# A change to a kernel

A Trainium2 kernel in raw Bass. Each change is traced through the code before it is run; then its result is given, and at the end why.

## The inputs

From the reference program:

~~~python
kernel_name = 'mk_xattn_ffn_d1_seqx_r4_51f25f'
~~~

The reference program's inputs, by name, type and shape:

~~~text
x: float32 [4, 512, 512]
itok_BxS_13_99985: int32 [4, 512]
ctx_2048: float32 [4, 512, 512]
L0_ffn_router_w: float32 [8, 512]
L0_ffn_wg: float32 [8, 512, 512]
L0_ffn_wu: float32 [8, 512, 512]
L0_ffn_wd: float32 [8, 512, 512]
~~~

## The kernel

This version passes the check below. Parts that the changes do not touch are left out, as marked.

~~~python
from contextlib import ExitStack
import concourse.bass as bass
from concourse import mybir
ALU = mybir.AluOpType
ACT = mybir.ActivationFunctionType
X = mybir.AxisListType.X
F32 = mybir.dt.float32
F32R = mybir.dt.float32r
BF16 = mybir.dt.bfloat16
F16 = mybir.dt.float16
I16 = mybir.dt.int16
I32 = mybir.dt.int32
U32 = mybir.dt.uint32
P = 128
N = 2048
D = 512
K = D // P
TILES = N // P
E1, E2 = 4, 8
B1 = TILES + E1 - 1
B2 = TILES + E2 - 1
# ... lines 22 to 24 left out
QMAX = 127.0
CAP = N + P
FILLER_BLOCK = E2 * CAP
SCRATCH_ROWS = FILLER_BLOCK + P
# ... lines 29 to 34 stand in the diff
DVE_COLS = 512
# ... lines 36 to 48 stand in the diff
EXTRA_CUTS = (0, 704, 1376, 2048)
SCALE_PIECES = len(EXTRA_CUTS) - 1
FIRST_PIECE = (3, 11)
EXTRA_SUMS = {FIRST_PIECE[i] + j: (i, j) for i in range(2) for j in range(SUM_PIECES)}
# ... lines 53 to 56 left out
def moe_program(nc, x_in, tokens_in, ctx_in, router_in, weights_in, out):
    with ExitStack() as whole:
        stack = [whole]
        def sb(name, shape, dt):
            return stack[-1].enter_context(nc.sbuf_tensor(name, shape, dt))
        def sem(name):
            return whole.enter_context(nc.semaphore(name))
        x1_rows = nc.dram_tensor("x1_rows", [SCRATCH_ROWS, ROW], F32).ap()
        bank = [whole.enter_context(nc.psum_tensor(f"bank{i}", [P, D], F32)) for i in range(8)]
# ... lines 66 to 72 left out
        row = [sb(f"row{i}", [P, ROW], F32) for i in range(ROWS)]
        squares = sb("squares", [P, D], F32)
        x1T = sb("x1T", [P, D], F32)
        filler = sb("filler", [P, ROW], F32)
        ident = sb("ident", [P, P], F32)
        ident16 = sb("ident16", [P, P], BF16)
        before = sb("before", [P, P], F32)
# ... lines 80 to 85 left out
        iota = sb("iota", [P, P], F32)
# ... lines 87 to 89 left out
        token1 = sb("token1", [P, TILES], F32)
# ... lines 91 to 95 left out
        earlier = sb("earlier", [P, E1 * TILES], F32)
# ... lines 97 to 119 left out
        ln2 = [sb(f"ln2_{i}", [P, 5], F32) for i in range(2)]
# ... lines 121 to 126 left out
        ebase16 = sb("ebase16", [P, E2], BF16)
        early_full = sb("early_full", [P, E2], I32)
        expert_block = sb("expert_block", [P, E2], F32)
# ... lines 130 to 132 left out
        taken_full_ends = sb("taken_full_ends", [P, 3 * E2], I32)
        late_first = sb("late_first", [P, RUNS], F32)
        early_reached, late_reached = sb("early_reached", [P, E2 + 2], F32), sb("late_reached", [P, RUNS + 2], F32)
        early_delta, late_delta = sb("early_delta", [P, E2 + 2], F32), sb("late_delta", [P, RUNS + 2], F32)
        expert_step = sb("expert_step", [P, RUNS], F32)
        in_run = [sb(f"in_run{i}", [P, RUNS], F32) for i in range(2)]
        picked = [sb(f"picked{i}", [P, RUNS + 2], F32) for i in range(2)]
# ... lines 140 to 150 stand in the diff
        fac = [sb(f"fac{i}", [P, 3], F32) for i in range(2)]
        with ExitStack() as inner:
            stack.append(inner)
            h = sb("h", [P, D], F32)
# ... lines 155 to 180 left out
        def cols_of(slots, col, n=1):
            if slots[0] < EARLY:
                tile, first = staged[slots[0] // 3], slots[0] % 3
            else:
                tile, first = late_rows, slots[0] - EARLY
            if len(slots) == 1:
                return tile[:, first * ROW + col:first * ROW + col + n]
            three = tile[:, first * ROW:(first + len(slots)) * ROW].rearrange("p (s c) -> p s c", c=ROW)
            return three[:, :, col:col + n]
        hT_ps, pT_ps, x1T_ps, y_ps = bank[0], bank[1], bank[2], bank[3]
        a_ps = [bank[4], bank[5]]
        counts_ps, mean_ps, logits_ps = bank[6][:, 0:E2], bank[6], bank[7]
        tT_ps = bank[0][:, 0:D // 2].bitcast(BF16)
# ... lines 194 to 200 stand in the diff
        iota_read, part_made = sem("iota_read"), sem("part_made")
        consts_ready = sem("consts_ready")
        ctx_in_sem = [sem(f"ctx_in{e}") for e in range(E1)]
        ctx_hi_ready, ctx_lo_ready = sem("ctx_hi_ready"), sem("ctx_lo_ready")
        router_sum_ready, router_mean_ready, centred = (
            sem(n) for n in ("router_sum_ready", "router_mean_ready", "centred"))
        sorting, sort_pe, placing = sem("sorting"), sem("sort_pe"), sem("placing")
        hot_ready, pool_hot_ready = sem("hot_ready"), sem("pool_hot_ready")
        flagged, blocks_hot_ready, pool_hi_ready = sem("flagged"), sem("blocks_hot_ready"), sem("pool_hi_ready")
        table_read, sorted1, experts1_ready, tables1_ready, gathering = (
            sem(n) for n in ("table_read", "sorted1", "experts1_ready", "tables1_ready", "gathering"))
        staged_in = [sem(f"staged_in{i}") for i in range(2)]
        staged_early_in = [sem(f"staged_early_in{i}") for i in range(2)]
        abs_ready, mean_ready, w_mean_ready, w_scale_ready = (
            sem(n) for n in ("abs_ready", "mean_ready", "w_mean_ready", "w_scale_ready"))
        dve_part, act_part, cut_ready = sem("dve_part"), sem("act_part"), sem("cut_ready")
        extra_in, extra_abs_ready, extra_total_ready, extra_mean_ready, extra_scale_ready, extra_part = (
            sem(n) for n in ("extra_in", "extra_abs_ready", "extra_total_ready", "extra_mean_ready", "extra_scale_ready",
                             "extra_part"))
        x_in_sem = [sem(f"x_in{i}") for i in range(RING)]
        stats_ready, moments_ready, var_ready, rstd1_ready = (
            sem(n) for n in ("stats_ready", "moments_ready", "var_ready", "rstd1_ready"))
        h_ready, hT_ready, hT_hi_ready, hT_lo_ready = (sem(n) for n in ("h_ready", "hT_ready", "hT_hi_ready", "hT_lo_ready"))
        a_ready, sil_ready, p_ready = (sem(n) for n in ("a_ready", "sil_ready", "p_ready"))
        pT_ready, pT_hi_ready, pT_lo_ready = (sem(n) for n in ("pT_ready", "pT_hi_ready", "pT_lo_ready"))
        y_ready, x1_ready, mean2_ready, norm2 = (sem(n) for n in ("y_ready", "x1_ready", "mean2_ready", "norm2"))
        squares_ready, largest_ready = sem("squares_ready"), sem("largest_ready")
        x1T_ready, x1T_copied, logits_ready = (sem(n) for n in ("x1T_ready", "x1T_copied", "logits_ready"))
        best_ready, choice_ready, onehot_ready = sem("best_ready"), sem("choice_ready"), sem("onehot_ready")
# ... lines 230 to 240 stand in the diff
            sem(n) for n in ("prod_ready", "amax_ready", "inv_ready", "r_scale_ready", "out_scale_ready"))
        r8_ready, rT_ps_ready, rT_ready = (sem(n) for n in ("r8_ready", "rT_ps_ready", "rT_ready"))
        d_ready, out_ready, out_done = sem("d_ready"), sem("out_ready"), sem("out_done")
        POOL_TILES = 3
        def landed(b):
# ... lines 246 to 251 stand in the diff
            sp.dma_start(token_ids[:, :], tokens_in).then_inc(token_in, 16)
            sp.dma_start(router[:, :], router_in).then_inc(router_landed, 16)
            def load_context(e):
                sp.dma_start(ctx_raw[e], ctx_in[e]).then_inc(ctx_in_sem[e], 16)
            def load_weights(i):
                if i in (2, 3):
                    sp.dma_start(staged_of(i), weights_in[ORDER[i]]).then_inc(staged_early_in[i - 2], 16)
                    return
                if i >= 4:
                    last = i - 4 if i < 6 else i - 2
                    sp.wait_ge(dve_part, last + 1)
                    sp.wait_ge(act_part, last + 1)
                sp.dma_start(staged_of(i), weights_in[ORDER[i]]).then_inc(staged_in[i % 2], 16)
# ... lines 265 to 268 left out
            sp.wait_ge(gathering, 2)
            load_context(2)
            load_weights(2)
            load_weights(3)
            load_context(3)
            for i in range(4, len(ORDER)):
                load_weights(i)
# ... lines 276 to 281 stand in the diff
                if i == FIRST_PIECE[1] + ABOVE + 1:
                    sp.wait_ge(extra_part, SCALE_PIECES)
                    sp.dma_start(extra, weights_in[EXTRA[1]]).then_inc(extra_in, 16)
            def load(s):
                first = sp.value_load(base[s >= EARLY][s:s + 1, 0:1], min_val=0, max_val=SCRATCH_ROWS - P)
                sp.dma_start(cols_of([s], 0, ROW), x1_rows[bass.ds(first, P)]).then_inc(x1_in[s], 16)
            sp.wait_ge(slots_ready, 1)
            for b in range(EARLY_AFTER - ROWS + 1, EARLY_AFTER + 1):
                sp.wait_ge(row_out[b % ROWS], landed(b))
            for s in range(EARLY):
                if s % 3 == 0:
# ... lines 293 to 315 stand in the diff
            pool.iota(iota_i[:, :], [[1, P]], base=0, channel_multiplier=0).then_inc(made, 1)
            pool.iota(token1_i[:, :], [[P, TILES]], base=1, channel_multiplier=1).then_inc(made, 1)
            pool.memset(ones_wide, 1.0).then_inc(made, 1)
            pool.memset(before[:, :], 0.0).then_inc(made, 1)
            pool.memset(ones[:, :], 1.0).then_inc(made, 1)
            pool.wait_ge(made, 4)
            pool.affine_select(before[:, :], before[:, :], [[-1, P]], ALU.is_ge, 1.0, base=0,
                               channel_multiplier=1).then_inc(made, 1)
            pool.memset(ident[:, :], 0.0).then_inc(made, 1)
            pool.wait_ge(made, 7)
            pool.affine_select(ident[:, :], ident[:, :], [[-1, P]], ALU.not_equal, 1.0, base=0,
                               channel_multiplier=1).then_inc(made, 1)
            pool.memset(half_powers[:, :], -0.5).then_inc(made, 1)
            pool.memset(minus_one[:, :], -1.0).then_inc(made, 1)
            pool.memset(expert_step[:, :], 1.0).then_inc(made, 1)
            pool.memset(filler[:, :], 1.0).then_inc(made, 1)
            pool.wait_ge(made, 11)
            pool.memset(expert_step[:, 0:1], 0.0).then_inc(made, 1)
            pool.memset(expert_step[:, E2:E2 + 1], 1.0 - E2).then_inc(made, 1)
            pool.memset(expert_step[:, 2 * E2:], 0.0).then_inc(made, 1)
            pool.memset(early_first[:, 0:1], 0.0).then_inc(made, 1)
            pool.memset(late_first[:, 0:1], float(EARLY)).then_inc(made, 1)
            for runs, reached, delta in ((E2, early_reached, early_delta), (RUNS, late_reached, late_delta)):
# ... lines 339 to 346 stand in the diff
            pool.wait_ge(iota_read, 1)
            pool.memset(part_of_block, 1.0 / P).then_inc(part_made, 1)
            pool.wait_ge(placing, 1)
            wide = [P, TILES, B1]
# ... lines 351 to 379 left out
            def quantising(b):
                deviation_of(b)
                steps_of(b)
            def deviation_of(b):
                if not 0 <= b < B1:
                    return
                s, r = ln2[b % 2], row[b % ROWS]
                pool.wait_ge(squares_ready, b + 1)
# ... lines 388 to 393 stand in the diff
                pool.wait_ge(norm2, 7 * b + 1)
                pool.wait_ge(largest_ready, b + 1)
                pool.tensor_tensor(r[:, RSTD:INV + 1], s[:, 2:4], half_powers[:, :], ALU.pow).then_inc(norm2, 1)
# ... lines 397 to 404 stand in the diff
                pool.tensor_scalar(r[:, CUBE:CUBE + 1], s[:, 4:5], s[:, 4:5], s[:, 4:5],
                                   ALU.mult, ALU.mult).then_inc(norm2, 1)
            def place(b):
                if not 0 <= b < B1:
                    return
                if b >= ROWS:
                    pool.wait_ge(row_out[b % ROWS], landed(b - ROWS))
# ... lines 412 to 414 left out
            def store(b):
                if not 0 <= b < B1:
                    return
                pool.wait_ge(store_at_ready, b + 1)
                pool.wait_ge(norm2, 7 * b + 7)
                pool.indirect_dma_start(x1_rows, bass.IndirectOffsetOnAxis(ap=store_at[b % ROWS][:, :], axis=0),
                                        row[b % ROWS][:, :], None, bounds_check=SCRATCH_ROWS - 1, oob_is_err=False)\
                    .then_inc(row_out[b % ROWS], 16)
# ... lines 423 to 446 left out
            def factors_of(group):
                slots = list(GROUPS[group])
                few = slice(slots[0], slots[-1] + 1)
                late = slots[0] >= EARLY
                first, n = (EARLY, B2 - EARLY) if late else (0, EARLY)
                gu, gud = (by_slot[late][:, i * n + slots[0] - first:i * n + slots[-1] + 1 - first, None] for i in (0, 1))
# ... lines 453 to 479 stand in the diff
                    output_scale(u - 1)
                if 0 <= u - 4 < B2:
                    scatter(u - 4)
                for group in range(1, len(GROUPS)):
                    if u == GROUPS[group][0] - 1:
                        factors_of(group)
            pool.wait_ge(out_done, 16 * B2)
        @block.scalar
        def _(act):
# ... lines 489 to 536 left out
            def square(b):
# ... lines 538 to 542 left out
                nc.scalar.activation(squares[:, :], row[b % ROWS][:, 0:D], ACT.Square,
                                     bias=row[b % ROWS][:, NEG:NEG + 1],
                                     accum_out=ln2[b % 2][:, 1:2]).then_inc(squares_ready, 1)
# ... lines 546 to 595 left out
            def copy_by_slot(late):
                act.wait_ge(blocks_ready, late + 1)
                nc.scalar.activation(by_slot[late][:, :], by_slot_ps[late], ACT.Copy).then_inc(by_slot_ready, 1)
# ... lines 599 to 647 left out
            relu_square(1)
            quantise_prod(0)
            evict_tT(3)
            for u in range(2, STEPS):
# ... lines 652 to 658 stand in the diff
        @block.vector
        def _(dve):
            chain = sem("chain")
            count = [0]
# ... lines 663 to 666 left out
            dve.wait_ge(made, 2)
# ... lines 668 to 673 left out
            for e in range(1, E1):
                last = dve.tensor_scalar(at_least[:, e * TILES:(e + 1) * TILES], token_ids[:, :],
# ... lines 676 to 682 left out
            dve.wait_ge(made, 3)
            dve.tensor_tensor_scan(scan[:, :], ones_wide, member[:, :], 0.0, ALU.mult, ALU.add)
            link(dve.tensor_reduce(per_expert, m3, X, ALU.add))
            link(dve.tensor_tensor(earlier[:, :], scan[:, :], member[:, :], ALU.subtract))
            dve.sem_inc(sorting, 1)
            dve.wait_ge(router_landed, 16)
            dve.tensor_reduce(router_sum[:, :], router[:, :].rearrange("p (k e) -> p e k", k=K), X,
                              ALU.add).then_inc(router_sum_ready, 1)
# ... lines 691 to 697 stand in the diff
            link(dve.tensor_scalar(blocks, count_ps, 1.0 / P, 0.5 - 0.5 / P, ALU.max, ALU.add))
            link(dve.tensor_tensor(excess, blocks, count_ps, ALU.subtract))
            link(dve.tensor_tensor_scan(excess_sum, ones[:, 0:E1], excess, 0.0, ALU.mult, ALU.add))
            link(dve.tensor_tensor(lift, excess_sum, excess, ALU.subtract))
            wide = [P, E1, TILES]
            rank3 = bank[7][:, 0:E1 * TILES].rearrange("p (e t) -> p e t", e=E1)
# ... lines 704 to 711 left out
            wide = [P, TILES, B1]
            dve.tensor_tensor(block_hot, iota[:, None, 0:B1].to_broadcast(wide),
                              place_block[:, :, None].to_broadcast(wide), ALU.is_equal).then_inc(flagged, 1)
# ... lines 715 to 722 left out
            dve.tensor_scalar(gather1[:, :], table_ps, -1.0, 0.0, ALU.add, ALU.max).then_inc(sorted1, 1)
            wide = [P, B1, E1 - 1]
            started13 = started1[:, :].rearrange("p (b e) -> p b e", b=B1)
            link(dve.tensor_tensor(started13, iota[:, 0:B1, None].to_broadcast(wide),
                                   small[:, 4:5, 1:].to_broadcast(wide), ALU.is_ge))
            link(dve.tensor_reduce(expert1_f[:, :], started13, X, ALU.add))
            dve.tensor_copy(expert1[:, :], expert1_f[:, :]).then_inc(experts1_ready, 1)
            dve.tensor_scalar(pad1[:, :], table_ps, 0.0, BEYOND, ALU.is_equal, ALU.mult).then_inc(tables1_ready, 1)
# ... lines 731 to 737 stand in the diff
            dve.tensor_tensor(router3, router3, router_sum[:, None, :].to_broadcast([P, K, E2]),
                              ALU.subtract).then_inc(centred, 1)
            def low_half(e, part):
                first = part * K * D // 2
                cols = slice(e * K * D + first, e * K * D + first + K * D // 2)
                if part == 0:
                    dve.wait_ge(*((ctx_hi_ready, e + 1) if e < 2 else (pool_hi_ready, e - 1)))
                ins = dve.tensor_tensor(ctx_lo[:, cols], ctx_raw[e][:, first:first + K * D // 2],
# ... lines 746 to 753 left out
            def scale_of(i):
                m = ORDER[i]
                dve.wait_ge(w_mean_ready, i + 1)
                dve.reciprocal(w_scale[:, m:m + 1], w_mean[:, m:m + 1]).then_inc(w_scale_ready, 1)
# ... lines 758 to 771 left out
            def extra_total(x, i):
                dve.wait_ge(extra_abs_ready, SUM_PIECES * (x + 1))
                dve.tensor_reduce(abs_sum[:, 2 * i + 1:2 * i + 2], extra_sum[:, SUM_PIECES * x:SUM_PIECES * (x + 1)],
                                  X, ALU.add).then_inc(extra_total_ready, 1)
# ... lines 776 to 779 left out
            def extra_scale(x):
                m = EXTRA[x]
                dve.wait_ge(extra_mean_ready, x + 1)
                dve.reciprocal(w_scale[:, m:m + 1], w_mean[:, m:m + 1]).then_inc(extra_scale_ready, 1)
# ... lines 784 to 830 left out
            def residual(b):
# ... lines 832 to 834 left out
                if b >= 2:
                    dve.wait_ge(norm2, 7 * (b - 1))
                if b >= ROWS:
                    dve.wait_ge(row_out[b % ROWS], landed(b - ROWS))
                dve.scalar_tensor_tensor(row[b % ROWS][:, 0:D], y_ps[:, :], 1.0, x[b % RING], ALU.mult,
                                         ALU.add, accum_out=ln2[b % 2][:, 0:1]).then_inc(x1_ready, 1)
# ... lines 841 to 846 left out
            def largest(b):
# ... lines 848 to 850 left out
                dve.tensor_scalar(squares[:, :], squares[:, :], 0.0, 1e-37, ALU.max, ALU.max,
                                  accum_out=ln2[b % 2][:, 3:4]).then_inc(largest_ready, 1)
# ... lines 853 to 878 left out
            def next_link(ins):
                count[0] += 1
                ins.then_inc(chain, 1)
            def after_links():
                dve.wait_ge(chain, count[0])
            def slot_tables(late, runs, reached, first, delta):
                one, pick = in_run[late], picked[late]
                after_links()
# ... lines 887 to 904 stand in the diff
                after_links()
                dve.tensor_tensor_reduce(picked[late][:, 0:runs], one[:, 0:runs], gu_mean[:, 0:runs], 1.0, 0.0,
# ... lines 907 to 916 stand in the diff
            def early_slots():
                dve.wait_ge(counted, EARLY_AFTER + 1)
                next_link(dve.tensor_scalar(early_full[:, :], counts_ps, 1.0 / P, 0.5 / P - 0.5, ALU.mult, ALU.add))
                after_links()
                dve.sem_inc(counts_read, 1)
                dve.tensor_tensor(early_delta[:, 1:E2], expert_block[:, 1:], early_full[:, 0:E2 - 1], ALU.subtract)
# ... lines 923 to 932 left out
                next_link(dve.tensor_tensor(taken_full_ends[:, 0:E2], early_left[:, :], early_capped[:, 0:E2],
                                            ALU.subtract))
                yield
                after_links()
                next_link(dve.tensor_scalar(late_delta[:, 0:1], taken_full_ends[:, 0:1], -1.0 - EARLY, None, ALU.add))
                yield
# ... lines 939 to 945 stand in the diff
                after_links()
                dve.sem_inc(counts_read, 1)
                next_link(dve.tensor_tensor_scan(late_first[:, 1:], at[:, E2:], at[:, 0:2 * E2], float(EARLY),
                                                 ALU.add, ALU.subtract))
                dve.tensor_tensor(late_delta[:, 1:2 * E2], at[:, 1:2 * E2], at[:, E2:3 * E2 - 1], ALU.subtract)
                dve.tensor_scalar(late_delta[:, 2 * E2:RUNS], at[:, 3 * E2 - 1:], -1.0, float(FILLER_BLOCK // P),
# ... lines 952 to 955 left out
            def mean_products():
                means = w_mean[:, :].rearrange("p (e k) -> p k e", k=3)
                wide = [P, 2, E2]
                gu, gud = (m[:, 0:2 * E2].rearrange("p (r e) -> p r e", r=2) for m in (gu_mean, gud_mean))
# ... lines 960 to 971 left out
            def quantise(b):
                if not 0 <= b < B2:
                    return
                dve.wait_ge(x1_in[b], 16)
                if b >= 2:
                    dve.wait_ge(tT_ready, b - 1)
                else:
                    dve.wait_ge(hT_ready, B1)
                dve.tensor_scalar(t8[b % 2][:, :], cols_of([b], 0, D), cols_of([b], NEG), cols_of([b], SCALE),
                                  ALU.add, ALU.mult).then_inc(t8_ready, 1)
            def product_of(b):
                if not 0 <= b < B2:
                    return
                dve.wait_ge(u_ready, b + 1)
                dve.wait_ge(relu2_ready, b + 1)
                if b >= 2:
                    dve.wait_ge(r8_ready, b - 1)
                dve.tensor_tensor(prod[b % 2][:, :], u_ps[b % 2][:, :], relu2[:, :], ALU.mult)\
                    .then_inc(prod_ready, 1)
            def largest_product(b):
                if not 0 <= b < B2:
                    return
                dve.wait_ge(prod_ready, b + 1)
                if b >= 2:
                    dve.wait_ge(out_scale_ready, b - 1)
                f = fac[b % 2]
                dve.tensor_reduce(f[:, 0:1], prod[b % 2][:, :], X, ALU.max,
                                  apply_absolute_value=True).then_inc(amax_ready, 1)
            def product_scale(b):
                if not 0 <= b < B2:
                    return
# ... lines 1003 to 1012 stand in the diff
                dve.wait_ge(d_ready, b + 1)
                dve.wait_ge(out_scale_ready, b + 1)
                dve.scalar_tensor_tensor(cols_of([b], 0, D), down_bank(b)[:, :], out_scale[:, b:b + 1],
                                         cols_of([b], 0, D), ALU.mult, ALU.add).then_inc(out_ready, 1)
# ... lines 1017 to 1127 left out
            top_logits(B1 - 1)
            choice(B1 - 1)
            one_hot(B1 - 1)
            quantise(2)
# ... lines 1132 to 1156 stand in the diff
            pe.wait_ge(made, 6)
            pe.wait_ge(sorting, 1)
            width = E1 * TILES
            pe.matmul(bank[7][:, 0:width], before[:, :], member[:, :], start=True, stop=False)
            pe.matmul(bank[7][:, 0:width], ones[:, :], earlier[:, :], start=False, stop=True)
# ... lines 1162 to 1167 left out
            for i in range(TILES - POOL_TILES):
# ... lines 1169 to 1173 left out
                last = pe.matmul(bank[6][:, 0:B1], row_hot[:, POOL_TILES + i, :], block_hot[:, POOL_TILES + i, :],
                                 start=(i == 0), stop=(i == TILES - POOL_TILES - 1))
            last.then_inc(sort_pe, 1)
            pe.wait_ge(table_read, 1)
            pe.wait_ge(consts_ready, 1)
            pe.matmul(counts_ps, ones16[:, :], ebase16[:, :], start=True, stop=True)
            def transpose1(ps, src):
                for k in range(K):
                    last = pe.transpose(ps[:, k * P:(k + 1) * P], src[:, k * P:(k + 1) * P], ident[:, :])
                return last
            def product1(ps, hi, lo, e, b=None):
                pairs = [(hi, ctx_hi), (hi, ctx_lo), (lo, ctx_hi)]
                for n, (left, right) in enumerate(pairs):
# ... lines 1187 to 1192 left out
                    for k in range(K):
                        last = pe.matmul(ps[:, :], left[:, k * P:(k + 1) * P],
# ... lines 1195 to 1247 left out
            def transpose_x1(b):
# ... lines 1249 to 1253 left out
                transpose1(x1T_ps, row[b % ROWS]).then_inc(x1T_ready, 1)
            def logits(b):
# ... lines 1256 to 1260 left out
                for k in range(K):
                    last = pe.matmul(logits_ps[:, 0:E2], x1T[:, k * P:(k + 1) * P],
                                     router[:, k * E2:(k + 1) * E2], start=(k == 0), stop=(k == K - 1))
                last.then_inc(logits_ready, 1)
# ... lines 1265 to 1278 left out
            def transpose2(ps, src):
                for k in range(K):
                    last = pe.transpose(ps[:, k * P:(k + 1) * P], src[:, k * P:(k + 1) * P].bitcast(BF16),
                                        ident16[:, :])
                return last
            def product2(ps, left, e, kind):
                for k in range(K):
                    last = pe.matmul(ps[:, :], left[:, k * P:(k + 1) * P],
# ... lines 1287 to 1290 left out
            def load_ffn_expert(b):
                if not 0 <= b < B2:
                    return
                if b in (0, EARLY):
                    pe.wait_ge(experts2_ready, 1 if b < EARLY else 2)
                ffn_expert[b] = pe.value_load(expert2[b >= EARLY][b:b + 1, 0:1], min_val=0, max_val=E2 - 1)
            def spread_means(late):
                if late:
                    pe.wait_ge(counts_read, 2)
# ... lines 1300 to 1306 stand in the diff
                    return
                pe.wait_ge(t8_ready, b + 1)
                if b >= 1:
                    pe.wait_ge(qT_ready, b)
                else:
                    pe.wait_ge(hT_lo_ready, B1)
                transpose2(tT_ps, t8[b % 2]).then_inc(tT_ready, 1)
            def gate_product(b):
                if not 0 <= b < B2:
                    return
                pe.wait_ge(qT_ready, b + 1)
# ... lines 1318 to 1322 left out
                if b == 1:
                    pe.wait_ge(by_slot_ready, 1)
# ... lines 1325 to 1344 left out
            def down_product(b):
                if not 0 <= b < B2:
                    return
                pe.wait_ge(rT_ready, b + 1)
# ... lines 1349 to 1362 stand in the diff
                    pe.matmul(bank[3][:, :], iota16[:, :], iota16[:, None, :].to_broadcast([P, K, P]),
                              start=True, stop=True)
            sum_mean(0)
# ... lines 1366 to 1417 left out
            load_ffn_expert(3)
            transpose_r(0)
            for u in range(3, B2):
# ... lines 1421 to 1433 stand in the diff
def kernel(x, itok_BxS_13_99985, ctx_2048, L0_ffn_router_w, L0_ffn_wg, L0_ffn_wu, L0_ffn_wd):
    import numpy as np
    import concourse.bacc as bacc
# ... lines 1437 to 1456 left out
~~~

## The check

Each version is built for the chip and then run in the instruction-level simulator with its race detector on. The run must end, and the outputs must be finite and agree with the reference within bounds. A version can fail by a data race, a semaphore race, a deadlock, NaN or inf, wrong values, a read of memory that it has not written, or a refusal by the build. The simulator fills memory that was never written with NaN and refuses most reads of bytes that still belong to an earlier tile. The race detector takes semaphore waits and drains, with what follows from them, as order. Queue order serves between TensorE's matmuls and transposes, except in the row-tile case below; on another engine it does not order a compute instruction's write after an earlier compute instruction's read, whatever the distance. It also counts as data races, when nothing orders them, two engines on one PSUM bank and 32-partition quadrant, reads included; two matmuls from different row tiles of one tiling mode into one bank and quadrant; and two Pool instructions in which different Q7 cores both read or both write the same 16 partitions, the cores being counted from each operand's start partition. A wait on an engine's compute instruction covers its earlier compute instructions. Most reads of SBUF or PSUM bytes last written under another tensor's name are refused, padding included.

## Change 1, to the kernel above

~~~diff
--- before.py
+++ after.py
@@ -29,6 +29,7 @@
 ROW = D + 8
 RSTD, INV, SCALE, NEG, TOKEN, CUBE = range(D, D + 6)
 BEYOND = 1.0e9
+MASKED = 1 << 20
 EARLY, EARLY_AFTER = 5, 14
 FULL = 9
 RUNS = 2 * E2 + 1
@@ -36,13 +37,11 @@
 RING, ROWS = 5, 3
 WARM_UP = (4, 5, 4)
 TICKS, STEPS = B1 + 1, B2 + 5
-SIZES = 3
 GROUPS = [range(0, 3), range(3, EARLY), range(EARLY, FULL), range(9, 11), range(11, 15), range(15, 19), range(19, B2)]
 EXTRA = (21, 22)
 ORDER = [m for m in range(MATS) if m not in EXTRA]
 ABOVE = 2
 assert len(ORDER) == TICKS + ABOVE
-FIRST_FILLS = 2
 X_MATRIX = 19
 X_USERS = range(RING - 1, B1, RING)
 SUM_PIECES = 4
@@ -140,11 +139,13 @@
         slot_block = [sb(f"slot_block{i}", [P, 2], F32) for i in range(2)]
         base = [sb(f"base{i}", [P, 1], I32) for i in range(2)]
         expert2 = [sb(f"expert2_{i}", [P, 1], I32) for i in range(2)]
-        bound = sb("bound", [P, E2], I32)
+        run_last = sb("run_last", [P, RUNS], F32)
+        begins = sb("begins", [P, 1], F32)
         gu_mean, gud_mean = sb("gu_mean", [P, RUNS], F32), sb("gud_mean", [P, RUNS], F32)
-        slot_means = [sb(f"slot_means{i}", [P, 2], F32) for i in range(2)]
-        spread = sb("spread", [P, 2 * B2], F32)
-        by_slot = [sb("by_slot0", [P, 2 * EARLY], F32), sb("by_slot1", [P, 2 * (B2 - EARLY)], F32)]
+        slot_means = [sb("slot_means0", [P, 2], F32), sb("slot_means1", [P, 3], F32)]
+        spread = sb("spread", [P, 3 * (B2 - EARLY)], F32)
+        by_slot = [sb("by_slot0", [P, 2 * EARLY], F32), sb("by_slot1", [P, 3 * (B2 - EARLY)], F32)]
+        masked, late_token = sb("masked", [P, B2 - EARLY], I32), sb("late_token", [P, B2 - EARLY], I32)
         cap_scale, down_size = sb("cap_scale", [P, B2], F32), sb("down_size", [P, B2], F32)
         least_max = sb("least_max", [P, B2], F32)
         out_scale = sb("out_scale", [P, B2], F32)
@@ -194,7 +195,7 @@
         g_ps, u_ps = [bank[4], bank[3]], [bank[1], bank[2]]
         rT_ps, d_ps = bank[7][:, 0:D // 2].bitcast(BF16), [bank[5], bank[6]]
         router_ps = bank[4][:, 0:E2]
-        by_slot_ps = [bank[3][:, 0:2 * EARLY], bank[6][:, 256:256 + 2 * (B2 - EARLY)]]
+        by_slot_ps = [bank[3][:, 0:2 * EARLY], bank[0][:, 256:256 + 3 * (B2 - EARLY)]]
         def down_bank(b):
             return {B2 - 2: u_ps[1], B2 - 1: g_ps[1]}.get(b, d_ps[b % 2])
         made, token_in, router_landed = sem("made"), sem("token_in"), sem("router_landed")
@@ -230,11 +231,11 @@
         ranked, index_ready, counted, counts_read = (sem(n) for n in ("ranked", "index_ready", "counted", "counts_read"))
         store_at_ready = sem("store_at_ready")
         row_out = [sem(f"row_out{i}") for i in range(ROWS)]
-        filler_out, bound_ready, filled = sem("filler_out"), sem("bound_ready"), sem("filled")
+        filler_out, masked_ready, late_token_ready = (sem(n) for n in ("filler_out", "masked_ready", "late_token_ready"))
         slots_ready, experts2_ready, blocks_ready = (sem(n) for n in ("slots_ready", "experts2_ready", "blocks_ready"))
         spread_ready, by_slot_ready = sem("spread_ready"), sem("by_slot_ready")
         x1_in = [sem(f"x1_in{s}") for s in range(B2)]
-        sizes = sem("sizes")
+        first_sizes, sizes = sem("first_sizes"), sem("sizes")
         t8_ready, tT_ready, qT_ready = (sem(n) for n in ("t8_ready", "tT_ready", "qT_ready"))
         g_ready, u_ready, relu_ready, relu2_ready = (sem(n) for n in ("g_ready", "u_ready", "relu_ready", "relu2_ready"))
         prod_ready, amax_ready, inv_ready, r_scale_ready, out_scale_ready = (
@@ -246,6 +247,8 @@
             return 16 * (b // ROWS + 1)
         def group_of(s):
             return next(i for i, slots in enumerate(GROUPS) if s in slots)
+        def sizes_of(group):
+            return 3 * group
         block = whole.enter_context(nc.Block())
         @block.sync
         def _(sp):
@@ -276,6 +279,9 @@
                 if i == 5:
                     sp.wait_ge(made, 12)
                     sp.dma_start(x1_rows[FILLER_BLOCK:SCRATCH_ROWS], filler[:, :]).then_inc(filler_out, 16)
+                if i == 12:
+                    heads = x1_rows[0:FILLER_BLOCK].rearrange("(e c) w -> c e w", c=CAP)
+                    sp.dma_start(heads[0:P], filler[:, None, :].to_broadcast([P, E2, ROW])).then_inc(filler_out, 16)
                 if i == FIRST_PIECE[0] + ABOVE + 1:
                     sp.wait_ge(ctx_lo_ready, E1)
                     sp.dma_start(extra, weights_in[EXTRA[0]]).then_inc(extra_in, 16)
@@ -293,23 +299,12 @@
                     sp.wait_ge(dve_part, len(ORDER) - 1 + s // 3)
                     sp.wait_ge(act_part, len(ORDER) - 1 + s // 3)
                 load(s)
-            def fill(e):
-                last = sp.value_load(bound[0:1, e:e + 1], min_val=0, max_val=FILLER_BLOCK - P)
-                sp.dma_start(x1_rows[bass.ds(last, P)], filler[:, :]).then_inc(filled, 16)
-            sp.wait_ge(bound_ready, 1)
-            for e in range(FIRST_FILLS):
-                fill(e)
             sp.wait_ge(slots_ready, 2)
             for b in range(B1 - ROWS, B1):
                 sp.wait_ge(row_out[b % ROWS], landed(b))
             sp.wait_ge(y_ready, B1)
-            for s in range(EARLY, FULL):
-                load(s)
-            for e in range(FIRST_FILLS, E2):
-                fill(e)
-            sp.wait_ge(filled, E2 * 16)
-            sp.wait_ge(filler_out, 16)
-            for s in range(FULL, B2):
+            sp.wait_ge(filler_out, 32)
+            for s in range(EARLY, B2):
                 load(s)
         @block.gpsimd
         def _(pool):
@@ -339,8 +334,9 @@
                 pool.memset(reached[:, runs:runs + 1], 0.0).then_inc(made, 1)
                 pool.memset(delta[:, runs:runs + 1], 0.0).then_inc(made, 1)
                 pool.memset(delta[:, runs + 1:], 1.0).then_inc(made, 1)
-            pool.memset(early_delta[:, 0:1], -1.0).then_inc(made, 1)
+            pool.memset(early_delta[:, 0:1], 0.0).then_inc(made, 1)
             pool.memset(gu_mean[:, 2 * E2:], 1.0).then_inc(made, 1)
+            pool.memset(run_last[:, 2 * E2:], float(FILLER_BLOCK)).then_inc(made, 1)
             pool.memset(gud_mean[:, 2 * E2:], 1.0).then_inc(made, 1)
             for r in row:
                 pool.memset(r[:, CUBE + 1:], 0.0).then_inc(made, 1)
@@ -388,6 +384,10 @@
                 pool.tensor_scalar(s[:, 2:3], s[:, 1:2], 1e-10 / D, 1e-10 * EPS, ALU.mult, ALU.add).then_inc(norm2, 1)
                 pool.tensor_copy(r[:, TOKEN:TOKEN + 1].bitcast(I32), gather1[:, b:b + 1]).then_inc(norm2, 1)
             def steps_of(b):
+                roots_of(b)
+                ratio_of(b)
+                cube_of(b)
+            def roots_of(b):
                 if not 0 <= b < B1:
                     return
                 s, r = ln2[b % 2], row[b % ROWS]
@@ -397,8 +397,17 @@
                 pool.wait_ge(norm2, 7 * b + 3)
                 pool.tensor_scalar(r[:, SCALE:SCALE + 1], r[:, INV:INV + 1], r[:, RSTD:RSTD + 1], QMAX,
                                    ALU.min, ALU.mult).then_inc(norm2, 1)
+            def ratio_of(b):
+                if not 0 <= b < B1:
+                    return
+                s, r = ln2[b % 2], row[b % ROWS]
+                pool.wait_ge(norm2, 7 * b + 3)
                 pool.tensor_scalar(s[:, 4:5], r[:, INV:INV + 1], s[:, 3:4], r[:, RSTD:RSTD + 1],
                                    ALU.mult, ALU.mult).then_inc(norm2, 1)
+            def cube_of(b):
+                if not 0 <= b < B1:
+                    return
+                s, r = ln2[b % 2], row[b % ROWS]
                 pool.wait_ge(norm2, 7 * b + 5)
                 pool.tensor_scalar(s[:, 4:5], s[:, 4:5], 1.0, 1.0 / QMAX, ALU.max, ALU.mult).then_inc(norm2, 1)
                 pool.wait_ge(norm2, 7 * b + 6)
@@ -453,27 +462,44 @@
                 for s in slots:
                     pool.wait_ge(x1_in[s], 16)
                 pool.wait_ge(by_slot_ready, late + 1)
+                if slots[0] == EARLY:
+                    pool.tensor_scalar(masked[:, :], by_slot[1][:, 2 * n:3 * n], token1[:, 0:1], float(MASKED),
+                                       ALU.is_ge, ALU.mult).then_inc(masked_ready, 1)
                 pool.tensor_tensor(cap_scale[:, few, None], cols_of(slots, CUBE), gu, ALU.mult).then_inc(sizes, 1)
                 pool.tensor_tensor(down_size[:, few, None], cols_of(slots, CUBE), gud, ALU.mult).then_inc(sizes, 1)
-                pool.wait_ge(sizes, SIZES * group + 1)
+                pool.wait_ge(sizes, sizes_of(group - 1) + 1)
                 pool.tensor_tensor(least_max[:, few], cap_scale[:, few], minus_one[:, few], ALU.pow).then_inc(sizes, 1)
+                if late:
+                    which = slice(slots[0] - EARLY, slots[-1] + 1 - EARLY)
+                    pool.wait_ge(masked_ready, 1)
+                    pool.tensor_tensor(late_token[:, which, None], cols_of(slots, TOKEN).bitcast(I32),
+                                       masked[:, which, None], ALU.add).then_inc(late_token_ready, 1)
             def output_scale(b):
-                pool.wait_ge(sizes, SIZES * (group_of(b) + 1))
+                if group_of(b) == 0:
+                    pool.wait_ge(first_sizes, 3)
+                else:
+                    pool.wait_ge(sizes, sizes_of(group_of(b)))
                 pool.wait_ge(amax_ready, b + 1)
                 pool.tensor_scalar(out_scale[:, b:b + 1], fac[b % 2][:, 0:1], least_max[:, b:b + 1],
                                    down_size[:, b:b + 1], ALU.max, ALU.mult).then_inc(out_scale_ready, 1)
             def scatter(b):
                 pool.wait_ge(out_ready, b + 1)
-                pool.indirect_dma_start(out, bass.IndirectOffsetOnAxis(ap=cols_of([b], TOKEN).bitcast(I32), axis=0),
+                if b < EARLY:
+                    token = cols_of([b], TOKEN).bitcast(I32)
+                else:
+                    pool.wait_ge(late_token_ready, group_of(b) - group_of(EARLY) + 1)
+                    token = late_token[:, b - EARLY:b - EARLY + 1]
+                pool.indirect_dma_start(out, bass.IndirectOffsetOnAxis(ap=token, axis=0),
                                         cols_of([b], 0, D), None, bounds_check=N - 1, oob_is_err=False)\
                     .then_inc(out_done, 16)
             deviation_of(B1 - 1)
             store(B1 - 3)
-            steps_of(B1 - 1)
             place(B1 - 2)
-            factors_of(0)
+            roots_of(B1 - 1)
+            store(B1 - 2)
+            ratio_of(B1 - 1)
             place(B1 - 1)
-            store(B1 - 2)
+            cube_of(B1 - 1)
             store(B1 - 1)
             for u in range(STEPS):
                 if 0 <= u - 1 < B2:
@@ -652,7 +678,7 @@
                 relu_square(u)
                 if u > 2:
                     evict_tT(u + 1)
-                if u == 3:
+                if u == 4:
                     copy_by_slot(1)
                 evict_rT(u - 2)
                 quantise_prod(u - 1)
@@ -691,7 +717,7 @@
             dve.wait_ge(made, 8)
             dve.tensor_copy(ident16[:, :], ident[:, :])
             dve.tensor_copy(before16[:, :], before[:, :])
-            dve.tensor_scalar(expert_block[:, :], iota[:, 0:E2], float(CAP // P), None, ALU.mult)
+            dve.tensor_scalar(expert_block[:, :], iota[:, 0:E2], float(CAP // P), 1.0, ALU.mult, ALU.add)
             dve.tensor_copy(early_reached[:, E2 + 1:], token1[:, 0:1])
             dve.tensor_copy(late_reached[:, RUNS + 1:], token1[:, 0:1])
             dve.wait_ge(sort_pe, 1)
@@ -731,7 +757,8 @@
             dve.tensor_scalar(valid[:, :], table_ps, 0.0, None, ALU.is_gt).then_inc(table_read, 1)
             dve.tensor_copy(ones16[:, :], ones[:, :])
             dve.tensor_scalar(from16[:, :], before[:, :], -1.0, 1.0, ALU.mult, ALU.add)
-            dve.tensor_scalar(ebase16[:, :], iota[:, 0:E2], float(CAP // P), None, ALU.mult).then_inc(consts_ready, 1)
+            dve.tensor_scalar(ebase16[:, :], iota[:, 0:E2], float(CAP // P), 1.0, ALU.mult,
+                              ALU.add).then_inc(consts_ready, 1)
             router3 = router[:, :].rearrange("p (k e) -> p k e", k=K)
             dve.wait_ge(router_mean_ready, 1)
             link(dve.tensor_scalar(router_sum[:, :], router_ps, 1.0 / D, None, ALU.mult))
@@ -887,18 +914,25 @@
                 next_link(dve.tensor_scalar(reached[:, 0:runs], first[:, 0:runs], token1[:, 0:1], None, ALU.is_lt))
                 yield
                 after_links()
-                next_link(dve.tensor_tensor_reduce(pick[:, 0:runs + 2], reached[:, :], delta[:, :], 1.0, 0.0,
-                                                   ALU.mult, ALU.add, slot_block[late][:, 0:1]))
+                dve.tensor_tensor_reduce(pick[:, 0:runs + 2], reached[:, :], delta[:, :], 1.0, 0.0,
+                                         ALU.mult, ALU.add, slot_block[late][:, 0:1])
+                next_link(dve.tensor_tensor(one[:, 0:runs], reached[:, 0:runs], reached[:, 1:runs + 1], ALU.subtract))
                 yield
                 after_links()
-                dve.tensor_scalar(base[late][:, :], slot_block[late][:, 0:1], float(P), float(FILLER_BLOCK),
-                                  ALU.mult, ALU.min).then_inc(slots_ready, 1)
+                if late:
+                    next_link(dve.tensor_tensor_reduce(picked[0][:, 0:runs], one[:, 0:runs], run_last[:, 0:runs],
+                                                       1.0, 0.0, ALU.mult, ALU.add, begins[:, 0:1]))
+                    after_links()
+                    dve.scalar_tensor_tensor(base[1][:, :], slot_block[1][:, 0:1], float(P), begins[:, 0:1],
+                                             ALU.mult, ALU.min).then_inc(slots_ready, 1)
+                else:
+                    dve.tensor_scalar(base[0][:, :], slot_block[0][:, 0:1], float(P), None,
+                                      ALU.mult).then_inc(slots_ready, 1)
                 next_link(dve.tensor_tensor_reduce(pick[:, 0:runs], reached[:, 0:runs], expert_step[:, 0:runs],
                                                    1.0, 0.0, ALU.mult, ALU.add, slot_block[late][:, 1:2]))
                 yield
                 after_links()
                 dve.tensor_copy(expert2[late][:, :], slot_block[late][:, 1:2]).then_inc(experts2_ready, 1)
-                next_link(dve.tensor_tensor(one[:, 0:runs], reached[:, 0:runs], reached[:, 1:runs + 1], ALU.subtract))
                 yield
             def slot_factors(late, runs, slots):
                 one, n = in_run[late], len(slots)
@@ -907,10 +941,16 @@
                                          ALU.mult, ALU.add, slot_means[late][:, 0:1])
                 next_link(dve.tensor_tensor_reduce(picked[1 - late][:, 0:runs], one[:, 0:runs], gud_mean[:, 0:runs],
                                                    1.0, 0.0, ALU.mult, ALU.add, slot_means[late][:, 1:2]))
+                kinds = 2
+                if late:
+                    kinds = 3
+                    dve.wait_ge(slots_ready, 2)
+                    next_link(dve.scalar_tensor_tensor(slot_means[1][:, 2:3], slot_block[1][:, 0:1], float(P),
+                                                       base[1][:, 0:1], ALU.mult, ALU.subtract))
                 yield
                 after_links()
-                wide = [P, 2, n]
-                dve.tensor_tensor(spread[:, 0:2 * n].rearrange("p (k s) -> p k s", k=2),
+                wide = [P, kinds, n]
+                dve.tensor_tensor(spread[:, 0:kinds * n].rearrange("p (k s) -> p k s", k=kinds),
                                   ident[:, None, slots[0]:slots[0] + n].to_broadcast(wide),
                                   slot_means[late][:, :, None].to_broadcast(wide), ALU.mult).then_inc(spread_ready, 1)
                 yield
@@ -939,7 +979,8 @@
             def late_slots():
                 at = taken_full_ends
                 dve.wait_ge(counted, B1)
-                dve.tensor_copy(bound[:, :], counts_ps).then_inc(bound_ready, 1)
+                next_link(dve.tensor_scalar(run_last[:, 0:2 * E2].rearrange("p (r e) -> p r e", r=2),
+                                            counts_ps[:, None, :].to_broadcast([P, 2, E2]), -float(P), None, ALU.add))
                 dve.tensor_scalar(at[:, E2:2 * E2], counts_ps, 1.0 / P, 0.5 / P - 0.5, ALU.mult, ALU.add)
                 next_link(dve.tensor_scalar(at[:, 2 * E2:], counts_ps, 1.0 / P, 0.5 - 0.5 / P, ALU.mult, ALU.add))
                 yield
@@ -1003,10 +1044,24 @@
                 f = fac[b % 2]
                 dve.wait_ge(amax_ready, b + 1)
                 dve.reciprocal(f[:, 1:2], f[:, 0:1]).then_inc(inv_ready, 1)
-                dve.wait_ge(sizes, SIZES * (group_of(b) + 1))
+                if group_of(b) == 0:
+                    dve.wait_ge(first_sizes, 3)
+                else:
+                    dve.wait_ge(sizes, sizes_of(group_of(b)))
                 dve.wait_ge(inv_ready, b + 1)
                 dve.tensor_scalar(f[:, 2:3], f[:, 1:2], cap_scale[:, b:b + 1], QMAX, ALU.min, ALU.mult)\
                     .then_inc(r_scale_ready, 1)
+            def first_factors():
+                slots = list(GROUPS[0])
+                few = slice(slots[0], slots[-1] + 1)
+                gu, gud = (by_slot[0][:, i * EARLY:i * EARLY + len(slots), None] for i in (0, 1))
+                for s in slots:
+                    dve.wait_ge(x1_in[s], 16)
+                dve.wait_ge(by_slot_ready, 1)
+                dve.tensor_tensor(cap_scale[:, few, None], cols_of(slots, CUBE), gu, ALU.mult).then_inc(first_sizes, 1)
+                dve.tensor_tensor(down_size[:, few, None], cols_of(slots, CUBE), gud, ALU.mult).then_inc(first_sizes, 1)
+                dve.wait_ge(first_sizes, 1)
+                dve.reciprocal(least_max[:, few], cap_scale[:, few]).then_inc(first_sizes, 1)
             def output(b):
                 if not 0 <= b < B2:
                     return
@@ -1132,25 +1187,35 @@
             cut(B1 + ABOVE)
             row_index(B1 - 1)
             product_of(0)
+            first_factors()
             largest_product(0)
             product_scale(0)
             quantise(3)
             late = late_slots()
             next(late)
             product_of(1)
-            for u in range(2, STEPS):
-                next(late, None)
-                next(late, None)
-                if u > 2:
+            for _ in range(4):
+                next(late)
+            largest_product(1)
+            product_scale(1)
+            quantise(4)
+            next(late)
+            product_of(2)
+            largest_product(2)
+            product_scale(2)
+            for _ in late:
+                pass
+            quantise(5)
+            product_of(3)
+            for u in range(4, STEPS):
+                if u > 4:
                     quantise(u + 1)
-                next(late, None)
-                next(late, None)
                 largest_product(u - 1)
-                next(late, None)
+                if u == B2:
+                    output(u - 4)
                 product_scale(u - 1)
-                next(late, None)
-                next(late, None)
-                output(u - 4)
+                if u != B2:
+                    output(u - 4)
                 product_of(u)
         @block.tensor
         def _(pe):
@@ -1300,7 +1365,7 @@
                 else:
                     pe.wait_ge(x1_ready, B1)
                 pe.wait_ge(spread_ready, late + 1)
-                n = 2 * (B2 - EARLY) if late else 2 * EARLY
+                n = 3 * (B2 - EARLY) if late else 2 * EARLY
                 pe.matmul(by_slot_ps[late], ones[:, :], spread[:, 0:n], start=True, stop=True).then_inc(blocks_ready, 1)
             def transpose_q(b):
                 if not 0 <= b < B2:
@@ -1349,14 +1414,12 @@
                 if b == 0:
                     pe.wait_ge(cut_ready, MATS)
                     pe.wait_ge(p_ready, B1 - 1)
-                elif b == 1:
-                    pe.wait_ge(by_slot_ready, 2)
-                elif b < B2 - 2:
-                    pe.wait_ge(out_ready, b - 1)
                 elif b == B2 - 2:
                     pe.wait_ge(prod_ready, B2 - 1)
-                else:
+                elif b == B2 - 1:
                     pe.wait_ge(relu_ready, B2 - 1)
+                elif b > 1:
+                    pe.wait_ge(out_ready, b - 1)
                 product2(down_bank(b), rT[b % 2], ffn_expert[b], 2).then_inc(d_ready, 1)
             def warm_up(n):
                 for _ in range(n):
@@ -1421,13 +1484,13 @@
                 gate_product(u)
                 up_product(u)
                 load_ffn_expert(u + 1)
+                if u == 4:
+                    spread_means(1)
                 transpose_q(u + 1)
-                if u == 3:
-                    spread_means(1)
                 transpose_r(u - 2)
                 down_product(u - 3)
+            down_product(B2 - 3)
             transpose_r(B2 - 2)
-            down_product(B2 - 3)
             down_product(B2 - 2)
             transpose_r(B2 - 1)
             down_product(B2 - 1)
~~~

### Trace

1. Hunks in order (B1 = 19, B2 = 23, EARLY = 5, CAP = 2176).
- `MASKED` added; `SIZES`, `FIRST_FILLS` dropped.
- `bound` gone; new `run_last`, `begins`, `masked`, `late_token`; `spread`, `by_slot1` become 54 columns, `slot_means1` 3.
- `by_slot_ps[1]` moves from bank 6 to `bank[0][:, 256:310]`.
- New semaphores `masked_ready`, `late_token_ready`, `first_sizes`; `sizes_of(group) = 3 * group`.
- SP: filler into the first 128 rows of each expert block at `i == 12`; `fill` removed; late loads wait `filler_out` 32.
- Pool: `early_delta[0]` = 0; memset of `run_last[:, 16:]`, one more `made` increment.
- Pool: `steps_of` split in three; `masked`, `late_token` computed; `scatter` uses `late_token`; `factors_of(0)` removed; tail reordered.
- ACT: `copy_by_slot(1)` moves to `u == 4`.
- DVE: `expert_block`, `ebase16` gain 1; `slot_tables` clamps `base[1]` by `begins`; third factor kind; `run_last` from `counts_ps`; `first_factors`; main loop reordered.
- PE: late width 54; `down_product(1)` loses its `by_slot_ready` 2 wait; `spread_means(1)` at `u == 4` before `transpose_q(5)`; tail swap.

2. Do the `sizes` counts agree? Pool now runs groups 1 to 6, three increments each. Group 1 waits `sizes_of(0) + 1` = 1 for its first product, and its consumers wait 3. Group 3 waits 7, consumers 9. Group 6 waits 16, consumers 18, the total. Group 0 consumers wait `first_sizes` 3, which `first_factors` reaches with its reciprocal. `late_token_ready` rises once for each of groups 2 to 6; `scatter(5)` waits 1 and `scatter(22)` waits 6 − 2 + 1 = 5. All reachable.

3. `norm2` order for b = 18: deviation 2, roots 2, ratio 1, cube 2, total 7 in the old order. `ratio_of` waits 7b + 3, the `pow` that writes INV and RSTD. `store(18)` follows `cube_of(18)` and waits 7b + 7, which covers the row.

4. Scratch rows. The seed matmul gives 128 · (17e + 1), so expert e stores from row 2176e + 128, and 2048 tokens end at 2176(e + 1). The head DMA writes rows 2176e to 2176e + 127, disjoint from the stores. A late slot starts at `min(slot_block * P, count - P)`. For an expert with 40 tokens that is 2176e + 40: 88 head rows, then 40 stored rows. The head rows are covered by `sp.wait_ge(filler_out, 32)`, the stored rows by the `row_out` waits. The shift `slot_block * P - base` is 88, and `is_ge token1` (p + 1) marks partitions 0 to 87, which get 2^20 added and fall beyond `bounds_check=N - 1`. The source repeats with step 0, which the Trainium skill's "DMA: Bandwidth & Descriptors" allows for a source. No unwritten read appears.

5. New DVE operands. The `slot_block` reduce lost its link, but the next instruction carries one, and a wait covers earlier instructions. `begins` is written, then `after_links()`, then read as the SBUF second input. `base[1]` is read after `dve.wait_ge(slots_ready, 2)`. `run_last[:, 0:16]` has a single PSUM input and is linked before `counts_read` rises. The effect of the extra `made` increment is not traced.

6. Bank 6 after the removed wait. `down_product(1)` writes `d_ps[1]` = bank 6, which still holds `counts_ps`. PE passes `pe.wait_ge(counts_read, 2)` in `spread_means(1)` earlier in the same trip `u == 4`, and `by_slot_ps[1]` has left that bank. Closed by that wait.

7. Can the reordered loops deadlock? `spread_means(1)` needs `spread_ready` 2, raised in `for _ in late: pass`. DVE before that point needs `u_ready` 3, `r8_ready` 1, `out_scale_ready` 1 and `x1_in[4]`, all produced before PE's `u == 4`. PE's `transpose_q(5)` needs `quantise(5)`, which follows the generator and waits on `x1_in[5]` and `tT_ready` 4. ACT's `copy_by_slot(1)` waits `blocks_ready` 2, raised before `transpose_q(5)`. Pool's `factors_of(2)` at `u == 4` then gets `by_slot_ready` 2. The printed waits form no cycle.

8. Bank 0 now holds both `tT_ps` (fp32 columns 0 to 255) and `by_slot_ps[1]` (256 to 309), on all 128 partitions. The Trainium skill's "PSUM — Partial Sum Buffer" states that two engines on one bank and quadrant collide even at disjoint columns, so every PE write must be ordered against every ACT read of the bank.
- PE, u = 4: gate(4), up(4), `spread_means(1)` writes, `transpose_q(5)` writes, `transpose_r(2)`, `down_product(1)`.
- PE, u = 5: gate(5), up(5), `transpose_q(6)` writes, `transpose_r(3)`.
- ACT, u = 4: `relu_square(4)`, `evict_tT(5)`, `copy_by_slot(1)` reads, `evict_rT(2)`, `quantise_prod(3)`.

9. `spread_means(1)` against the eviction of block 4: `gate_product(4)` has `pe.wait_ge(qT_ready, b + 1)` = 5. Ordered. `transpose_q(5)` against the copy: the copy stands after `evict_tT(5)`, whose body is left out but which consumes that transpose. Both writes of trip 4 therefore precede the copy.

10. Is `transpose_q(6)` ordered after the copy? Its waits are `t8_ready` 7 and `qT_ready` 6.
- `qT_ready` 6 marks `evict_tT(5)`, the ACT instruction before the copy, so it does not cover it.
- `t8_ready` 7 comes from `quantise(6)` at DVE u = 5, which waits `x1_in[6]` and `tT_ready` 5.
- DVE before it: `largest_product(3)` waits `out_scale_ready` 2; `product_scale(3)` waits `sizes` 3, group 1, which needs only `by_slot_ready` 1; `output(0)` waits `d_ready` 1 and `out_scale_ready` 1; `product_of(4)` waits `relu2_ready` 5 and `r8_ready` 3.
- Those ACT counts belong to `relu_square(4)` and `quantise_prod(2)` (u = 3), both ahead of the copy. Pool first waits for `by_slot_ready` 2 in `factors_of(2)`, after `output_scale(3)`, and DVE first depends on that group at `product_scale(5)`, after `quantise(6)`.
- PE's own printed waits before it: `down_product(1)` has `rT_ready` 2, from `evict_rT(1)` at u = 3; `gate_product(5)` has `qT_ready` 6, and `by_slot_ready` only for `b == 1`.
- The remaining waits of gate, up and `transpose_r` are left out.

The diff removes PE's wait on `by_slot_ready` 2 and adds none before the next bank 0 write. On the printed lines, PE's write of bank 0 in `transpose_q(6)` and ACT's read of `bank[0][:, 256:310]` are unordered.

11. Tail. `down_product(20)` waits `out_ready` 19 (`output(18)`, DVE u = 22), `down_product(21)` waits `prod_ready` 22, `down_product(22)` waits `relu_ready` 22. At u = 23 `output(19)` moves ahead of `product_scale(22)` and needs `d_ready` 20, from PE's last loop trip. These are met in order.

12. Counts, shapes and scratch coverage close, and no cycle or illegal operand shows in the printed lines. The one fault followed to its end is step 10: with order taken only from waits, the ACT copy out of bank 0 and the PE transpose of block 6 into bank 0 have none on any schedule. The shifted `made` count stays untraced and ranks below it. The forecast is a PSUM bank data race on bank 0 around trips 4 and 5.

Verdict before the run: it fails with a data race (chance of passing: 10 in 100).

### Result

The version failed with a data race.

~~~text
PsumBankConflict: PSUM bank conflict (core 0): PE WRITE(bank0) and the earlier Activation READ(bank0) both use PSUM bank 0, partitions 0-31, and nothing orders them: the earlier instruction is Activation instruction #178 and engine PE is only synchronized with Activation instructions through #177.
Prior Instruction I-1780 : ACT Activation wait:S[blocks_ready]>=2 out=[dt.float32@by_slot1_set:[[54, 128], [1, 54]]] in=[dt.float32@bank0_set+256:[[512, 128], [1, 54]], 0, 1, 0] func=ActivationFunctionType.Copy  update:S[by_slot_ready]++1
Current Instruction I-6013 :  PE Matmult wait:S[qT_ready]>=6 out=[dt.bfloat16@bank0_set:[[1024, 128], [1, 128]]] in=[dt.bfloat16@ident16_set:[[128, 128], [1, 128]], dt.bfloat16@t8_0_set:[[512, 128], [1, 128]]] start_tensor_calc=True stop_tensor_calc=True is_transpose=True tile_size=(128, 128) tile_position=(0, 0) 
~~~

## Trying a fix

Step 10 found this: Activation #178, I-1780, is `copy_by_slot(1)`, one past the #177 that PE knows through `qT_ready` 6; I-6013 is `transpose_q(6)`. The transpose must wait for `by_slot_ready` 2; with `down_product(1)` now off that bank, its old wait belongs here.

~~~diff
--- before.py
+++ after.py
@@ -1376,4 +1376,6 @@
                 else:
                     pe.wait_ge(hT_lo_ready, B1)
+                if b == EARLY + 1:
+                    pe.wait_ge(by_slot_ready, 2)
                 transpose2(tT_ps, t8[b % 2]).then_inc(tT_ready, 1)
             def gate_product(b):
~~~

`by_slot_ready` reaches 2 when the copy completes, so block 6's transpose and every later PE write of bank 0 follow that read. No cycle should arise: the copy needs `blocks_ready` 2 and, through `evict_tT(5)`, `transpose_q(5)`, both issued in PE's previous trip. No count changes. What remains is a later fault hidden by this stop, in the tail or the shifted `made` count, so a pass is likely but not certain. Chance of passing: 87 in 100.

The patched version passed the check.

The run passes, so the wait closes the bank 0 conflict, with no deadlock and no further fault that the check sees; the patched version was not run on a chip. It cures the fault; `transpose_q(6)`, and the TensorE instructions queued behind it, can no longer run beside the copy. "now off that bank" is false: `down_product(1)` still writes bank 6, and the table left it. That `evict_tT(5)` needs `transpose_q(5)` rests on a left-out body.

## Why change 1 failed

The rule comes from the check and from the Trainium skill's "PSUM — Partial Sum Buffer", which agree: two engines on one bank and quadrant collide even at disjoint columns. That page reports an error status and mostly wrong data for the colliding reader, so on a chip the result could not be trusted if the two accesses overlapped in time (inferred).

Before the change the table lay in bank 6, and `down_product(1)` waited for its copy.

The trace in hindsight. Step 10 decided it, resting on step 8's bank rule. It rested partly on left-out lines (the waits of gate, up and `transpose_r`); the message settles them, since it finds no order from the copy to the PE write. Step 9 likewise assumed that the eviction waits on its transpose. Step 5's untraced `made` count was a doubt, not a second fault: the patched version keeps the extra increment and passes the check, with the counts, scratch rows and loop orders of steps 2 to 7 and 11 unchanged.

To carry over. When a change moves a PSUM view into a bank that TensorE writes again, find the first TensorE write to the same bank and quadrant that should follow the new reader. Check that a wait on it, or on an earlier TensorE instruction, follows from that reader or a later compute instruction or drain of its engine, directly or through another engine's waits. A wait removed with the old bank needs a counterpart on the new one unless other waits already give that order.
